# A change to a kernel

A Trainium2 kernel in raw Bass. Each change is traced through the code before it is run; then its result is given, and at the end why.

## The inputs

From the reference program:

~~~python
kernel_name = 'mk_hybrid_d1_jaxref_r8_5ee010'
~~~

The reference program's inputs, by name, type and shape:

~~~text
L0_attn_a_tokens: float32 [8, 256, 128]
L0_attn_a_Wq: float32 [128, 256]
L0_attn_a_Wkv: float32 [128, 1280]
L0_attn_a_Wout: float32 [1024, 128]
L0_attn_b_W: float32 [32, 128]
L0_attn_b_b: float32 [32]
L0_ffn_gate_w: float32 [32, 128]
L0_ffn_expert_gate: float32 [32, 64, 128]
L0_ffn_expert_up: float32 [32, 64, 128]
L0_ffn_expert_down: float32 [32, 128, 64]
L0_ffn_shared_gate_w: float32 [64, 128]
L0_ffn_shared_up_w: float32 [64, 128]
L0_ffn_shared_down_w: float32 [128, 64]
~~~

## The kernel

This version passes the check below. Parts that the changes do not touch are left out, as marked.

~~~python
from contextlib import ExitStack
import numpy as np
import concourse.bass as bass
from concourse import mybir
F32 = mybir.dt.float32
F32R = mybir.dt.float32r
I32 = mybir.dt.int32
ALU = mybir.AluOpType
ACT = mybir.ActivationFunctionType
AX = mybir.AxisListType
P = 128
B, L, D = 8, 256, 128
# ... lines 13 to 17 left out
NG = H // HG
NS = B * NG
E, I, TOPK, NGRP, TOPG = 32, 64, 8, 8, 4
EPG = E // NGRP
K = 32
CT = 4
# ... lines 24 to 26 left out
NE = E // 2
# ... lines 28 to 42 left out
WG0, WU0, WD0, WS0 = 0, NE * P, 2 * NE * P, 3 * NE * P
WF = WS0 + P
WSD = WF
PIECES = 32
STAGES = 6
PC = WF // PIECES
S0, O0 = 0, 4
W2, W0, W1 = 5, 6, 7
# ... lines 51 to 56 left out
        return self.by_name[name]
class Turns:
    def __init__(self):
        self.at = {}
        self.count = {MB: 0, W2: 0, W0: 0, W1: 0}
    def add(self, bank, *job):
        self.count[bank] += 1
        self.at[job] = (bank, self.count[bank])
def attention_turns(turns):
    order = [("xT", 0)]
    def coming(n, *names):
        return list(names) if n < B else []
    def late(q, *names):
        return list(names) if q >= 0 else []
    order += [("v", 0, t, k) for t in range(2) for k in range(2)] + [("qk", 0, 0), ("qk", 0, 1), ("g", 0, 0), ("g", 0, 1)]
    order += [("g", 0, j) for j in range(2, NQ)] + [("xT", 1)]
    for b in range(B):
        n, q, r = b + 1, b - 1, b - 2
# ... lines 75 to 90 stand in the diff
        if u + 1 < NU:
            turns.add(MB, "px", u + 1)
            turns.add(MB, "pl", u + 1)
            if u == 0:
                turns.add(MB, "pt", u + 1)
        if u:
            turns.add(MB, "fo", u - 1)
        if 2 <= u < NC + 2:
            turns.add(W1, "mx", u - 2)
            turns.add(W1, "ml", u - 2)
        if u and u + 1 < NU:
            turns.add(W1, "pt", u + 1)
        if 2 <= u < NC + 2:
            turns.add(W1, "mb", u - 2)
            turns.add(MB, "mu", u - 2)
            turns.add(W1, "mo", u - 2)
        if u == NU:
            turns.add(W1, "fo_b", NU - 1)
        if u + 1 < NU:
            turns.add(MB, "pc", u + 1)
def up_banks():
    at, last = {}, {}
# ... lines 113 to 122 left out
def hybrid_layer(nc, x_in, wa_in, wo_in, wb_in, bb_in, gw_in, wf_in, sd_in, band, wdram, out):
    turns = Turns()
    attention_turns(turns)
    expert_turns(turns)
    up_bank = up_banks()
    with ExitStack() as ctx:
        def sb(name, shape, dt=F32):
            return ctx.enter_context(nc.sbuf_tensor(name, shape, dt))
# ... lines 131 to 140 left out
        wfh = sb("wfh", [P, WF + P], F32R)
        wfl = sb("wfl", [P, WF + P], F32R)
# ... lines 143 to 150 left out
        rstd = sb("rstd", [P, CT])
        nmean = sb("nmean", [P, CT])
        shift = sb("shift", [P, CT])
        xnp = sb("xnp", [P, CT, P])
        x32 = sb("x32", [P, CH])
        fxh0 = sb("fxh0", [P, CH], F32R)
        fxl0 = sb("fxl0", [P, CH], F32R)
        th0 = sb("th0", [P, CT * E])
        sc = sb("sc", [P, CT * E])
        gs = sb("gs", [P, CT, NGRP + TOPG])
        g8 = sb("g8", [P, CT, 8])
        gr = sb("gr", [P, CT, 8])
        gm = sb("gm", [P, CT, NGRP + TOPG])
        gsel = sb("gsel", [P, CT * NGRP])
        ms = sb("ms", [P, CT, E])
        m8 = sb("m8", [P, CT, 8])
        mr = sb("mr", [P, CT, E])
        ws = sb("ws", [P, CT])
# ... lines 169 to 174 stand in the diff
        Z = Sems(ctx, nc, "full0 full5 full6 full7 free0 free5 free6 free7")
        ld = Sems(ctx, nc, "in_x0 in_x in_wv0 in_wv1 in_wq in_wp in_wo in_wf0 in_wf1 in_wf2 in_wf3 in_wf4 in_wf5 in_sd in_gw in_wb in_bb zeroed")
        cs = Sems(ctx, nc, "id0 id half rid ind0 ind rm rf sel fpad zero sel1 sdz wah wal wph wpl wfh wfl sdh sdl")
        A = Sems(ctx, nc, "stats mv ve rstd xn xTh vraw sqv n2v n2q nm nm_v rr vi vc0 vc vp S relu a av Oc sqO "
                          "sr sr_half n th nmx rec f1 ff fhi f")
        F = Sems(ctx, nc, "p_stats p_mv p_ve p_nm p_rstd p_sh p_xn p_x32 p_xl p_th p_sc p_gs p_g8 p_gr p_gm p_gsel p_ms p_m8 p_mr "
                          "p_ws p_wsel p_winv p_comb wput bc0 bc1 bc2 bc3 bc4 bc5 G U silu t h hh hl hl_last hls dn oT oT_b")
        M = Sems(ctx, nc, "m_stats m_mv m_ve m_nm m_rstd m_sh m_xn m_mx m_ls m_e m_es m_er m_w m_put m_get m_bs2")
        fin_out = ctx.enter_context(nc.semaphore("out_written"))
        def full(*job):
            bank, k = turns.at[job]
            return Z(f"full{bank}"), k
        def freed(*job):
            bank, k = turns.at[job]
            return Z(f"free{bank}"), k
        def bank_of(*job):
            return turns.at[job][0]
        def free_of(*job):
            return Z(f"free{turns.at[job][0]}")
        with ExitStack() as att:
            def ab(name, shape, dt=F32):
                return att.enter_context(nc.sbuf_tensor(name, shape, dt))
            wah = ab("wah", [P, WA], F32R)
            wal = ab("wal", [P, WA], F32R)
            xTh = ab("xTh", [P, L], F32R)
# ... lines 200 to 206 stand in the diff
            aT = ab("aT", [P, 2, HG, 2 * L])
            Osb = ab("Osb", [P, 2, NG, 2 * L])
            sqO = ab("sqO", [P, NG, 2 * L])
            OTs = ab("OTs", [P, NG, 2 * L])
            n2T = ab("n2T", [P, L])
            n2 = ab("n2", [P, 3, 2, 3 * H])
            nm = ab("nm", [P, 3, 2, 3 * H])
            rr = ab("rr", [P, 3, 2, 2 * H])
            vi = ab("vi", [P, 2, H])
            vc = ab("vc", [P, 2, H])
            n2o = ab("n2o", [P, 2, H])
            sr = ab("sr", [P, 2, H])
            nn = ab("nn", [P, 2, H])
            nmx = ab("nmx", [P, 2, H])
            rec = ab("rec", [P, 2, H])
            f1 = ab("f1", [P, 2, H])
            th = ab("th", [P, 2, H])
            ff = ab("ff", [P, 2, H])
            FT = ab("FT", [P, L], F32R)
            xnA = ab("xnA", [P, 2, P])
            stA = ab("stA", [P, 2, 6])
            mvA = ab("mvA", [P, 2, 2])
            veA = ab("veA", [P, 2])
            rsA = ab("rsA", [P, 2])
# ... lines 231 to 278 left out
        def _(sp):
# ... lines 280 to 289 left out
            def weight_piece(k):
                after(sp, cs("wfl"), k - STAGES + 1)
                sp.dma_start(wfs[:, k % STAGES, :], wf_in[:, k * PC:(k + 1) * PC]).then_inc(ld(f"in_wf{k % STAGES}"), 16)
            for k in range(STAGES):
# ... lines 294 to 297 left out
            for k in range(STAGES, PIECES):
                weight_piece(k)
            def spread_weights(u):
                sp.wait_ge(*freed("pc", u))
# ... lines 302 to 313 left out
                for k in range(len(PARTS) - 1):
                    a, b = PARTS[k], PARTS[k + 1]
                    if u == 0 and b == NE:
                        sp.wait_ge(cs("wfl"), PIECES)
# ... lines 318 to 335 left out
        def _(pool):
# ... lines 337 to 345 left out
            def inverse_deviation(r):
                pool.wait_ge(A("mv"), 2 * (r + 1))
                after(pool, A("xn"), 2 * r)
                g.tensor_scalar(veA[:, :], mvA[:, :, 1], LN_EPS, None, ALU.add).then_inc(A("ve"), 1)
# ... lines 350 to 369 left out
            def output_norms(q):
                pool.wait_ge(*freed("nt", q))
# ... lines 372 to 376 left out
            def last_output_norms(it):
                q = B - 1
                pool.wait_ge(*freed("nt", q))
# ... lines 380 to 387 left out
            def prep_deviation(u):
                pool.wait_ge(F("p_mv"), CT * (u + 1))
                after(pool, F("p_xn"), CT * u)
                g.tensor_scalar(ve[:, :], mv[:, :, 1], LN_EPS, None, ALU.add).then_inc(F("p_ve"), 1)
                g.tensor_scalar(nmean[:, :], mv[:, :, 0], -1.0, None, ALU.mult).then_inc(F("p_nm"), 1)
                pool.wait_ge(F("p_ve"), u + 1)
                g.tensor_tensor(rstd[:, :], ve[:, :], half[:, 1:2].to_broadcast([P, CT]), ALU.pow).then_inc(F("p_rstd"), 1)
                pool.wait_ge(F("p_nm"), u + 1)
                pool.wait_ge(F("p_rstd"), u + 1)
                g.tensor_tensor(shift[:, :], nmean[:, :], rstd[:, :], ALU.mult).then_inc(F("p_sh"), 1)
            def prep_low(u):
                pool.wait_ge(*freed("px", u))
# ... lines 400 to 404 left out
            for k, (name, cols) in enumerate(FIRST_WEIGHTS[2:]):
                pool.wait_ge(ld(name), 16)
                g.tensor_copy(wah[:, cols], wa[:, cols]).then_inc(cs("wph"), 1)
                pool.wait_ge(cs("wph"), k + 1)
                g.tensor_tensor(wal[:, cols], wa[:, cols], wah[:, cols].bitcast(F32), ALU.subtract).then_inc(cs("wpl"), 1)
            first_powers(0)
            inverse_deviation(1)
            first_powers(1)
            pool.wait_ge(A("rr"), 2)
            pool.wait_ge(A("vi"), 2)
            g.tensor_tensor(vc[:, 1, :], vi[:, 1, :], rr[:, 0, 1, H:2 * H], ALU.mult).then_inc(A("vc"), 2)
            scale_values(0, 1)
            for b in range(B):
                if b + 2 < B:
                    inverse_deviation(b + 2)
                if b:
                    output_norms(b - 1)
                if b + 1 < B:
                    for t in range(2):
                        value_scales(b + 1, t)
                        scale_values(b + 1, t)
# ... lines 426 to 431 stand in the diff
                after(pool, M("m_xn"), CT * c)
                g.tensor_scalar(mve[:, :], mmv[:, :, 1], LN_EPS, None, ALU.add).then_inc(M("m_ve"), 1)
                g.tensor_scalar(mnmean[:, :], mmv[:, :, 0], -1.0, None, ALU.mult).then_inc(M("m_nm"), 1)
                pool.wait_ge(M("m_ve"), c + 1)
                g.tensor_tensor(mrstd[:, :], mve[:, :], half[:, 1:2].to_broadcast([P, CT]), ALU.pow).then_inc(M("m_rstd"), 1)
                pool.wait_ge(M("m_nm"), c + 1)
                pool.wait_ge(M("m_rstd"), c + 1)
                g.tensor_tensor(mshift[:, :], mnmean[:, :], mrstd[:, :], ALU.mult).then_inc(M("m_sh"), 1)
            def hidden_low(u, p):
                n = pair(u, p)
                pool.wait_ge(F("hh"), n + 1)
                after(pool, F("dn"), n - RING + 1)
                g.tensor_tensor(hl[:, n % RING, :], hb[:, n % RING, :], hh[:, n % RING, :].bitcast(F32),
                                ALU.subtract).then_inc(F("hl"), 1)
# ... lines 446 to 453 stand in the diff
                        last_output_norms(1)
                    if u == 0 and p == 6:
                        last_output_scales()
                    if p == (3 if u else 4) and u + 1 < NU:
                        prep_low(u + 1)
                    if p == 12 and 1 <= u <= NC:
                        mix_deviation(u - 1)
                    if p == 14 and u + 2 < NU:
                        prep_deviation(u + 2)
        @block.scalar
        def _(act):
            s = nc.scalar
            def first_weights_high(k):
                name, cols = FIRST_WEIGHTS[k]
                act.wait_ge(ld(name), 16)
                s.activation(wah[:, cols], wa[:, cols], ACT.Copy).then_inc(cs("wah"), 1)
            first_weights_high(0)
            first_weights_high(1)
# ... lines 472 to 494 left out
            def relu(i):
                if i >= NS:
# ... lines 497 to 501 left out
            def keep_output(i):
# ... lines 503 to 507 left out
                if b >= 1:
                    act.wait_ge(*full("nb", b - 1))
                s.activation(sqO[:, g, :], PS[:, O0, :], ACT.Square).then_inc(A("sqO"), 1)
            def keep_norms(q):
                act.wait_ge(*full("nb", q))
                if q:
                    act.wait_ge(*full("nt", q - 1))
                s.activation(n2T[:, :], PS[:, bank_of("nb", q), 0:L], ACT.Copy).then_inc(free_of("nb", q), 1)
            def keep_factors(q):
                act.wait_ge(*full("ft", q))
                if q:
                    act.wait_ge(*full("F", q - 1, NG - 1))
                s.activation(FT[:, :], PS[:, bank_of("ft", q), 0:L], ACT.Copy).then_inc(free_of("ft", q), 1)
# ... lines 521 to 523 left out
            def weight_high(k):
                act.wait_ge(ld(f"in_wf{k % STAGES}"), 16 * (k // STAGES + 1))
                s.activation(wfh[:, k * PC:(k + 1) * PC], wfs[:, k % STAGES, :], ACT.Copy).then_inc(cs("wfh"), 1)
            def prep_normalise(u, tiles=range(CT)):
                act.wait_ge(F("p_sh"), u + 1)
                if u:
                    act.wait_ge(*full("px", u - 1))
                for t in tiles:
                    s.activation(xnp[:, t, :], Xt((u % NC) * CT + t), ACT.Identity, bias=shift[:, t:t + 1],
                                 scale=rstd[:, t:t + 1]).then_inc(F("p_xn"), 1)
            def prep_tokens(u):
                act.wait_ge(*full("px", u))
# ... lines 536 to 538 left out
                s.activation(x32[:, :], PS[:, bank_of("px", u), :], ACT.Copy).then_inc(F("p_x32"), 1)
                s.activation(fxh[u % 2][:, :], PS[:, bank_of("px", u), :], ACT.Copy).then_inc(free_of("px", u), 1)
# ... lines 541 to 551 left out
            def prep_weights(u):
                act.wait_ge(*full("pc", u))
                after(act, F("wput"), 16 * CT * u)
                s.activation(wTs[:, :], PS[:, bank_of("pc", u), 0:P], ACT.Copy).then_inc(free_of("pc", u), 1)
# ... lines 556 to 570 left out
            for b in range(B):
                n, q = b + 1, b - 1
                more, last = n < B, b == B - 1
                relu(NG * b + 1)
                if last:
                    prep_scores(0)
                if more:
                    square_pairs(n, 0)
                    square_pairs(n, 1)
                keep_output(NG * b)
                if more:
                    keep_values(n, 0, 0)
                    keep_values(n, 0, 1)
                if b:
                    keep_norms(q)
                weight_high(NG * b)
                relu(NG * b + 2)
                if more:
                    keep_values(n, 1, 0)
                    keep_values(n, 1, 1)
                    square_values(n, 0)
                keep_output(NG * b + 1)
                weight_high(NG * b + 1)
# ... lines 594 to 600 stand in the diff
                    keep_group(n, 0)
                    keep_group(n, 1)
# ... lines 603 to 616 stand in the diff
                    act.wait_ge(ld("in_sd"), 32)
                    s.activation(wfh[:, WSD:WSD + P], sdr[:, :], ACT.Copy).then_inc(cs("sdh"), 1)
                if b == B - 3:
                    prep_normalise(0)
                if b == B - 2:
                    prep_keep_logits(0)
            def gate(u, p):
                n = pair(u, p)
                act.wait_ge(F("G"), n + 1)
                rows = P if p < NE else I
                after(act, F("h"), n - 1)
                s.activation(sil[0:rows, n % 2, :], PS[0:rows, G0 + n % 2, :], ACT.Silu).then_inc(F("silu"), 1)
            def hidden_high(u, p):
                n = pair(u, p)
                act.wait_ge(F("h"), n + 1)
                if p < NE:
                    after(act, F("dn"), n - RING + 1)
                    s.activation(hh[:, n % RING, :], hb[:, n % RING, :], ACT.Copy).then_inc(F("hh"), 1)
# ... lines 635 to 664 left out
            def mix_exp(c):
                act.wait_ge(M("m_ls"), c + 1)
                after(act, M("m_w"), c)
                s.activation(ee[:, :, :], ls[:, :, :], ACT.Exp).then_inc(M("m_e"), 1)
            def mix_band(c):
                act.wait_ge(*full("mb", c))
                if c:
                    act.wait_ge(*full("mo", c - 1))
                s.activation(bs1[:, :, :], PS[:, bank_of("mb", c), :].rearrange("p (t l) -> p t l", t=CT),
                             ACT.Copy).then_inc(free_of("mb", c), 1)
            for u in range(NU):
                first = u == 0
                for p in range(NP):
                    if p == LAG - 1 and u:
                        keep_sum(u - 1)
                    gate(u, p)
                    if p:
                        hidden_high(u, p - 1)
# ... lines 683 to 692 stand in the diff
                            keep_factors(B - 1)
                    if 2 <= u < NC + 2 and p == 0:
                        mix_tokens(u - 2)
                    if u + 1 < NU:
                        if p in (0, 1) and not first:
                            prep_normalise(u + 1, range(p * CT // 2, (p + 1) * CT // 2))
                        if p == (3 if first else 2):
                            prep_tokens(u + 1)
                        if p == (5 if first else 4):
                            prep_keep_logits(u + 1)
                        if p == (6 if first else 5):
                            prep_scores(u + 1)
                        if p == (15 if first else 13):
                            prep_weights(u + 1)
                    if 2 <= u < NC + 2:
                        if p == 3:
                            mix_exp(u - 2)
                        if p == 5:
# ... lines 711 to 726 left out
        def _(dve):
# ... lines 728 to 756 left out
            def value_norms(n, t):
                dve.wait_ge(A("sqv"), 2 * n + t + 1)
                v_.tensor_reduce(n2[:, n % 3, t, 2 * H:3 * H], sqv[:, :].rearrange("p (h d) -> p h d", d=DV),
                                 AX.X, ALU.add).then_inc(A("n2v"), 1)
            def pair_norms(n, t):
                dve.wait_ge(*freed("qk", n, t))
                v_.tensor_reduce(n2[:, n % 3, t, 0:2 * H], sqqk[:, t, :].rearrange("p (h d) -> p h d", d=DK),
                                 AX.X, ALU.add).then_inc(A("n2q"), 1)
# ... lines 765 to 770 left out
            def squares(i):
                if i >= NS:
                    return
                for f in range(2):
                    dve.wait_ge(A("relu"), 2 * i + f + 1)
                    after(dve, A("av"), i - 1)
                    v_.scalar_tensor_tensor(aT[:, i % 2, 2 * f:2 * f + 2, :], PS[:, S0 + 2 * f:S0 + 2 * f + 2, :], 0.0,
                                            rl[:, f, :, :], ALU.max, ALU.mult).then_inc(A("a"), 1)
            def gather_norms(q):
                dve.wait_ge(*full("nt", q))
                after(dve, A("sr"), q)
                n2i = PS[:, bank_of("nt", q), 0:2 * P].rearrange("p (i c x) -> p i c x", i=2, c=NG)
                v_.tensor_copy(n2o[:, :, :].rearrange("p i (c x) -> p i c x", c=NG), n2i[:, :, :, 0:HG]).then_inc(
                    free_of("nt", q), 1)
            def output_factors(q):
# ... lines 786 to 795 left out
                if q:
                    dve.wait_ge(*full("ft", q - 1))
# ... lines 798 to 808 left out
                v_.tensor_tensor(OTs[:, g, :], Osb[:, q % 2, g, :], PS[:, bank_of("F", q, g), :],
                                 ALU.mult).then_inc(free_of("F", q, g), 1)
            def add_attention(q, it):
                dve.wait_ge(*full("y", q, it))
                v_.tensor_tensor(Xt(2 * q + it), Xt(2 * q + it), PS[:, bank_of("y", q, it), 0:P], ALU.add).then_inc(
                    free_of("y", q, it), 1)
            def weight_low(k):
                dve.wait_ge(cs("wfh"), k + 1)
                v_.tensor_tensor(wfl[:, k * PC:(k + 1) * PC], wfs[:, k % STAGES, :], wfh[:, k * PC:(k + 1) * PC].bitcast(F32),
                                 ALU.subtract).then_inc(cs("wfl"), 1)
            def prep_stats(u):
                if u < NC:
                    dve.wait_ge(*freed("y", 2 * u + 1, 1))
                else:
                    dve.wait_ge(*freed("mo", u - NC))
                for t in range(CT):
                    v_.bn_stats(stats[:, t, :], Xt((u % NC) * CT + t)).then_inc(F("p_stats"), 1)
                after(dve, F("p_sh"), u)
                dve.wait_ge(F("p_stats"), CT * (u + 1))
                for t in range(CT):
                    v_.bn_aggr(mv[:, t, :], stats[:, t, :]).then_inc(F("p_mv"), 1)
            def group_scores(u):
                dve.wait_ge(F("p_sc"), u + 1)
                v_.tensor_reduce(gs[:, :, 0:NGRP], sc[:, :].rearrange("p (t g e) -> p t g e", t=CT, e=EPG), AX.X,
                                 ALU.add).then_inc(F("p_gs"), 1)
# ... lines 834 to 853 left out
            def choose_experts(u):
# ... lines 855 to 857 left out
                v_.tensor_reduce(ws[:, :], m8[:, :, :], AX.X, ALU.add).then_inc(F("p_ws"), 1)
            def combine(u):
# ... lines 860 to 865 left out
                if u:
                    dve.wait_ge(*full("pc", u - 1))
# ... lines 868 to 873 left out
            v_.memset(wfl[I:P, WSD:WSD + P].bitcast(F32), 0.0).then_inc(cs("sdz"), 1)
# ... lines 875 to 903 left out
            first_value_floor(0)
            token_stats(1)
            for t in range(2):
                pair_norms(0, t)
                first_pair_floor(t)
            value_norms(0, 1)
            first_value_floor(1)
            normalise(1)
            squares(0)
            tokens_low(1)
            first_scale_values()
            dve.wait_ge(cs("sel1"), 2)
            dve.wait_ge(cs("fpad"), 1)
            for b in range(B):
                n, q, r = b + 1, b - 1, b - 2
                more, last = n < B, b == B - 1
                if r >= 0:
                    scale_output(r, 2)
# ... lines 922 to 927 stand in the diff
                    pair_norms(n, 1)
                if n + 1 < B:
                    normalise(n + 1)
                if last:
# ... lines 932 to 953 stand in the diff
                if more:
                    value_norms(n, 1)
# ... lines 956 to 963 stand in the diff
                if b == 0:
                    dve.wait_ge(cs("sdh"), 1)
                    v_.tensor_tensor(wfl[0:I, WSD:WSD + P], sdr[0:I, :], wfh[0:I, WSD:WSD + P].bitcast(F32),
# ... lines 967 to 976 stand in the diff
                if p < NE:
                    bank = up_bank[u, p][0]
                    dve.wait_ge(F("U"), u * NE + p + 1)
                    v_.tensor_tensor(PS[:, bank, :], sil[:, n % 2, :], PS[:, bank, :], ALU.mult).then_inc(F("t"), 1)
                    dve.wait_ge(F("t"), u * NE + p + 1)
                    part = next(k for k in range(len(PARTS) - 1) if p < PARTS[k + 1])
                    dve.wait_ge(F(f"bc{part}"), 32 * (u + 1))
                    after(dve, *low_of(n - RING))
                    v_.tensor_tensor(hb[:, n % RING, :], PS[:, bank, :], wbc[u % 2][:, p, :], ALU.mult).then_inc(F("h"), 1)
                else:
                    after(dve, *low_of(n - RING))
                    v_.tensor_tensor(hb[0:I, n % RING, :], sil[0:I, n % 2, :], PS[I:P, G0 + n % 2, :],
                                     ALU.mult).then_inc(F("h"), 1)
            def shared_low(u):
                dve.wait_ge(F("hh"), pair(u, NE) + 1)
                v_.tensor_tensor(hhs[I:P, :], hb[0:I, pair(u, NE) % RING, :], hhs[0:I, :].bitcast(F32),
                                 ALU.subtract).then_inc(F("hls"), 1)
            def add_experts(u):
                c = u % NC
                dve.wait_ge(*full("fo", u))
                v_.tensor_tensor(Xt(c * CT, CT), Xt(c * CT, CT), PS[:, bank_of("fo", u), :], ALU.add).then_inc(
# ... lines 998 to 1006 left out
            def mix_logits(c):
                dve.wait_ge(*full("ml", c))
                v_.tensor_tensor(lb[:, :, :], PS[:, bank_of("ml", c), 0:CT * K].rearrange("p (t k) -> p t k", t=CT),
                                 bb[:, :].unsqueeze(1).to_broadcast([P, CT, K]), ALU.add).then_inc(free_of("ml", c), 1)
# ... lines 1011 to 1015 left out
                                 ALU.subtract).then_inc(M("m_ls"), 1)
            def mix_weights(c):
                dve.wait_ge(M("m_e"), c + 1)
                v_.tensor_reduce(es[:, :], ee[:, :, :], AX.X, ALU.add).then_inc(M("m_es"), 1)
                dve.wait_ge(M("m_es"), c + 1)
                v_.reciprocal(er[:, :], es[:, :]).then_inc(M("m_er"), 1)
                dve.wait_ge(M("m_er"), c + 1)
                after(dve, M("m_put"), 16 * CT * (c - 1))
                v_.tensor_tensor(wS[:, c % 2, :, :], ee[:, :, :], er[:, :].unsqueeze(2).to_broadcast([P, CT, K]),
                                 ALU.mult).then_inc(M("m_w"), 1)
            def mix_halo(c):
                dve.wait_ge(*full("mu", c))
                if c:
                    dve.wait_ge(*full("mo", c - 1))
                v_.tensor_copy(bs2[:, :, :], PS[0:K, bank_of("mu", c), 0:CT // 2 * P].rearrange("p (t l) -> p t l", l=P)).then_inc(
                    free_of("mu", c), 1)
            def add_mix(c):
                dve.wait_ge(*full("mo", c))
                v_.tensor_tensor(Xt(c * CT, CT), Xt(c * CT, CT), PS[:, bank_of("mo", c), :], ALU.add).then_inc(
# ... lines 1035 to 1040 stand in the diff
                    hidden(u, p)
# ... lines 1042 to 1050 stand in the diff
                        if p == 12:
                            scale_output(B - 1, 0)
                            scale_output(B - 1, 1)
# ... lines 1054 to 1061 stand in the diff
                    if 2 <= u < NC + 2:
                        if p == 2:
                            mix_logits(u - 2)
                        if p == 4:
                            mix_weights(u - 2)
                        if p == 10:
                            mix_halo(u - 2)
                        if p == 12:
                            add_mix(u - 2)
                    if u + 1 < NU:
                        if p == (7 if first else 6):
                            group_scores(u + 1)
                        if p == (8 if first else 7):
                            choose_groups(u + 1)
                        if p == (9 if first else 8):
                            mask_scores(u + 1)
                        if p == (10 if first else 9):
                            choose_experts(u + 1)
                        if p == (12 if first else 10):
# ... lines 1081 to 1085 left out
                    if p == 14 and u + 2 < NU:
                        prep_stats(u + 2)
# ... lines 1088 to 1095 left out
            v_.tensor_tensor(Xt(NT - CT, h), Xt(NT - CT, h), PS[:, bank_of("fo", NU - 1), 0:h * P], ALU.add).then_inc(
                free_of("fo", NU - 1), 1)
            dve.wait_ge(*full("fo_b", NU - 1))
            v_.tensor_tensor(Xt(NT - h, h), Xt(NT - h, h), PS[:, bank_of("fo_b", NU - 1), 0:h * P], ALU.add).then_inc(
                free_of("fo_b", NU - 1), 1)
        @block.tensor
        def _(pe):
# ... lines 1103 to 1108 left out
            filled = {MB: 0, W2: 0, W0: 0, W1: 0}
            def turn(*job):
                bank, k = turns.at[job]
                filled[bank] += 1
                assert filled[bank] == k, (job, bank, k, filled[bank])
# ... lines 1114 to 1137 left out
            def score(i):
                if i >= NS:
# ... lines 1140 to 1165 left out
            def norms(q):
                pe.wait_ge(A("sqO"), NG * (q + 1))
                bank, done = turn("nb", q)
# ... lines 1169 to 1173 left out
            def transpose_norms(q):
                pe.wait_ge(*freed("nb", q))
                bank, done = turn("nt", q)
# ... lines 1177 to 1179 left out
            def transpose_factors(q):
                pe.wait_ge(A("f"), q + 1)
                bank, done = turn("ft", q)
# ... lines 1183 to 1185 left out
            def spread_factors(q, pair_of_groups):
                pe.wait_ge(*freed("ft", q))
                groups = (2 * pair_of_groups, 2 * pair_of_groups + 1)
                turns_of = [turn("F", q, g) for g in groups]
                for s in range(2):
                    for g, (bank, done) in zip(groups, turns_of):
                        rows = slice(SLOT * g, SLOT * (g + 1))
                        last = mm(PS[:, bank, s * L:(s + 1) * L], sel[rows, s, :], FT[rows, :], True, True)
                        if s == 1:
                            last.then_inc(done, 1)
            def project(q, it):
                for g in range(NG):
                    pe.wait_ge(*freed("F", q, g))
                bank, done = turn("y", q, it)
                nk = H * DV // P
                for k in range(nk):
                    last = mm(PS[:, bank, 0:P], OTs[:, k // 2, (k % 2) * L + it * P:(k % 2) * L + (it + 1) * P], wout[:, k, :],
                              k == 0, k == nk - 1)
                last.then_inc(done, 1)
            def prep_transpose(u):
                pe.wait_ge(F("p_xn"), CT * (u + 1))
                bank, done = turn("px", u)
# ... lines 1208 to 1220 left out
            def prep_combine(u):
                pe.wait_ge(F("p_comb"), u + 1)
                bank, done = turn("pc", u)
                nc.tensor.transpose(PS[:, bank, 0:P], comb[:, :, :].rearrange("p t e -> p (t e)"), ident[:, :]).then_inc(done, 1)
# ... lines 1225 to 1250 left out
            for b in range(B):
                n, q, r = b + 1, b - 1, b - 2
                more, last_batch = n < B, b == B - 1
                if b != 2:
                    score(NG * b + 1)
                if r >= 0:
                    spread_factors(r, 1)
                if last_batch:
                    prep_turn_logits(0)
                if more:
                    pe.wait_ge(*freed("xT", n))
                    pairs(n, 0)
                    pairs(n, 1)
                attend(NG * b)
                if more:
                    values(n, 0, 0)
                    values(n, 0, 1)
                if b:
                    norms(q)
                score(NG * b + 2)
                if more:
                    values(n, 1, 0)
                if b:
                    transpose_norms(q)
                if more:
                    values(n, 1, 1)
# ... lines 1277 to 1284 stand in the diff
                if more:
                    group(n, 0)
                    group(n, 1)
# ... lines 1288 to 1307 stand in the diff
                after(pe, F("silu"), n - 1)
# ... lines 1309 to 1317 stand in the diff
                if used is not None:
                    pe.wait_ge(F("h"), used + 1)
                if u == 0 and p == 1:
# ... lines 1321 to 1326 stand in the diff
                n = pair(u, p)
                pe.wait_ge(*low_of(n))
                if p == 0:
                    after(pe, F("oT"), u)
# ... lines 1331 to 1336 stand in the diff
                else:
                    cols = slice(WSD, WSD + P)
                    mm(PS[:, D0, :], wfh[:, cols], hhs[:, :], False, False)
                    mm(PS[:, D0, :], wfl[:, cols], hhs[:, :], False, True).then_inc(F("dn"), 1)
            def transpose_sum(u):
                pe.wait_ge(F("oT"), u + 1)
                bank, done = turn("fo", u)
                for t in range(CT):
                    last = nc.tensor.transpose(PS[:, bank, t * P:(t + 1) * P], oT[:, t * P:(t + 1) * P], ident[:, :])
                last.then_inc(done, 1)
            def mix_transpose(c):
                pe.wait_ge(M("m_xn"), CT * (c + 1))
                bank, done = turn("mx", c)
                for t in range(CT):
                    last = nc.tensor.transpose(PS[:, bank, t * P:(t + 1) * P], xnm[:, c % 2, t, :], ident[:, :])
                last.then_inc(done, 1)
            def mix_logits(c):
                pe.wait_ge(*freed("mx", c))
# ... lines 1355 to 1359 left out
                pe.wait_ge(M("m_get"), 16 * (c + 1))
                bank, done = turn("mb", c)
                for t in range(CT):
                    last = nc.tensor.transpose(PS[:, bank, t * P:(t + 1) * P], band4[:, t, 0:P], ident[:, :])
                last.then_inc(done, 1)
            def mix_halo(c):
                bank, done = turn("mu", c)
                for j in range(CT // 2):
                    last = nc.tensor.transpose(PS[0:K, bank, j * P:(j + 1) * P], band4[:, 2 * j, P:BW], ident[:, :])
                last.then_inc(done, 1)
            def mix_apply(c):
                pe.wait_ge(*freed("mb", c))
                pe.wait_ge(*freed("mu", c))
                bank, done = turn("mo", c)
                for t in range(CT):
                    o = PS[:, bank, t * P:(t + 1) * P]
                    last = mm(o, bs1[:, t, :], xnm[:, c % 2, t, :], True, t % 2 == 1)
                    if t % 2 == 0:
# ... lines 1378 to 1384 stand in the diff
            for u in range(NU):
                pe.wait_ge(F("p_xl"), u + 1)
                first = u == 0
                for p in range(NP):
                    n = pair(u, p)
                    if n >= LAG and p != LAG:
                        down(*divmod(n - LAG, NP))
                    gate_up(u, p)
                    if p == LAG:
# ... lines 1394 to 1406 stand in the diff
                        if p == 12:
                            spread_factors(B - 1, 0)
                        if p == 14:
                            spread_factors(B - 1, 1)
                        if p == 16:
                            project(B - 1, 0)
                            project(B - 1, 1)
                    if 2 <= u < NC + 2 and p == 0:
                        mix_transpose(u - 2)
                    if u + 1 < NU:
                        if p == (3 if first else 2):
                            prep_transpose(u + 1)
                        if p == (5 if first else 4):
                            prep_logits(u + 1)
                        if p == (6 if first else 5):
                            prep_turn_logits(u + 1)
                        if p == (14 if first else 12):
                            prep_combine(u + 1)
# ... lines 1425 to 1436 left out
            for job, ready, count, first in (("fo", F("oT"), NU, 0), ("fo_b", F("oT_b"), 1, CT // 2)):
                pe.wait_ge(ready, count)
                bank, done = turn(job, NU - 1)
# ... lines 1440 to 1486 left out
~~~

## The check

Each version is built for the chip and then run in the instruction-level simulator with its race detector on. The run must end, and the outputs must be finite and agree with the reference within bounds. A version can fail by a data race, a semaphore race, a deadlock, NaN or inf, wrong values, a read of memory that it has not written, or a refusal by the build. The simulator fills memory that was never written with NaN and refuses most reads of bytes that still belong to an earlier tile.

## Change 1, to the kernel above

~~~diff
--- before.py
+++ after.py
@@ -75,16 +75,20 @@
         order += late(r, ("F", r, 2), ("F", r, 3)) + ([("pt", 0)] if b == B - 1 else [])
         order += coming(n, ("qk", n, 0), ("qk", n, 1), ("v", n, 0, 0), ("v", n, 0, 1)) + late(q, ("nb", q))
         order += coming(n, ("v", n, 1, 0)) + late(q, ("nt", q)) + coming(n, ("v", n, 1, 1))
-        order += ([("px", 0)] if b == B - 2 else []) + ([("pc", 0)] if b == B - 1 else []) + late(r, ("y", r, 0))
+        order += ([("px", 0)] if b == B - 2 else []) + late(r, ("y", r, 0))
+        if b == B - 1:
+            order += [("pc", 0), ("y", r, 1), ("ft", q), ("F", q, 0), ("F", q, 1)]
+            break
         order += coming(n, ("g", n, 0), ("g", n, 1), ("g", n, 2))
         order += coming(n + 1, ("xT", n + 1)) + late(q, ("ft", q)) + late(r, ("y", r, 1))
         order += ([("pl", 0)] if b == B - 2 else []) + late(q, ("F", q, 0), ("F", q, 1))
     for k, job in enumerate(order):
         turns.add((W0, W1, W2)[k % 3], *job)
     r, q = B - 2, B - 1
-    order = [("F", r, 2), ("F", r, 3), ("nb", q), ("y", r, 0), ("nt", q), ("y", r, 1), ("ft", q)]
-    order += [("F", q, g) for g in range(NG)] + [("y", q, 0), ("y", q, 1)]
-    for k, job in enumerate(order):
+    for bank, job in ((W0, ("F", r, 2)), (W1, ("F", r, 3)), (W2, ("nb", q)), (W0, ("y", r, 0)), (W1, ("nt", q)),
+                      (W0, ("y", r, 1)), (W1, ("ft", q))):
+        turns.add(bank, *job)
+    for k, job in enumerate([("F", q, g) for g in range(NG)] + [("y", q, 0), ("y", q, 1)]):
         turns.add((W0, W1)[k % 2], *job)
 def expert_turns(turns):
     for u in range(NU + 1):
@@ -169,6 +173,7 @@
         winv = sb("winv", [P, CT])
         wsel = sb("wsel", [P, CT, E])
         comb = sb("comb", [P, CT, E])
+        wfs = sb("wfs", [P, STAGES, PC])
         lT = sb("lT", [P, P])
         wTs = sb("wTs", [P, P])
         PS = ctx.enter_context(nc.psum_tensor("PS", [P, 8, 512], F32))
@@ -200,7 +205,6 @@
             xTl = ab("xTl", [P, L], F32R)
             sqqk = ab("sqqk", [P, 2, 2 * QK])
             sqv = ab("sqv", [P, H * DV])
-            wfs = ab("wfs", [P, STAGES, PC])
             v = ab("v", [P, 2, 2, H * DV])
             qk = ab("qk", [P, NQ, 2 * L])
             rl = ab("rl", [P, 2, 2, 2 * L])
@@ -426,6 +430,7 @@
                 if b == B - 4:
                     prep_deviation(0)
                 if b == B - 2:
+                    prep_deviation(1)
                     prep_low(0)
             def mix_deviation(c):
                 pool.wait_ge(M("m_mv"), CT * (c + 1))
@@ -446,8 +451,6 @@
             for u in range(NU):
                 for p in range(NE if u < NU - 1 else NE - 1):
                     hidden_low(u, p)
-                    if u == 0 and p == 0:
-                        prep_deviation(1)
                     if u == 0 and p == 2:
                         last_output_norms(0)
                     if u == 0 and p == 5:
@@ -594,7 +597,7 @@
                 if b == B - 2:
                     prep_tokens(0)
                 if last:
-                    prep_weights(0)
+                    prep_normalise(1, range(0, CT // 2))
                 relu(NG * b + 3)
                 if more:
                     square_values(n, 1)
@@ -603,14 +606,19 @@
                 keep_output(NG * b + 2)
                 if more:
                     keep_group(n, 2)
+                if last:
+                    prep_weights(0)
                 if b:
                     tanh_norms(q)
                 weight_high(NG * b + 2)
                 relu(NG * b + 4)
                 if n + 1 < B:
                     tokens_high(n + 1)
+                if last:
+                    prep_normalise(1, range(CT // 2, CT))
+                    keep_factors(q)
                 keep_output(NG * b + 3)
-                if b:
+                if b and not last:
                     keep_factors(q)
                 weight_high(NG * b + 3)
                 if b == 0:
@@ -683,10 +691,8 @@
                     elif u:
                         hidden_high(u - 1, NE)
                     if first:
-                        if p == 0:
+                        if p == 1:
                             keep_norms(B - 1)
-                        if p == 2:
-                            prep_normalise(1)
                         if p == 8:
                             tanh_norms(B - 1)
                         if p == 11:
@@ -922,6 +928,8 @@
                     scale_output(r, 3)
                 if n + 1 < B:
                     token_stats(n + 1)
+                if b == B - 2:
+                    prep_stats(1)
                 squares(NG * b + 1)
                 if more:
                     pair_norms(n, 0)
@@ -932,22 +940,20 @@
                     group_scores(0)
                     choose_groups(0)
                     mask_scores(0)
+                if b:
+                    if not last:
+                        for k in range(NG * q, NG * b):
+                            weight_low(k)
+                    gather_norms(q)
+                squares(NG * b + 2)
+                if last:
                     choose_experts(0)
                     combine(0)
-                if b:
-                    for k in range(NG * q, NG * b):
-                        weight_low(k)
-                    gather_norms(q)
-                if last:
-                    weight_low(NG * b)
-                squares(NG * b + 2)
                 if more:
                     value_norms(n, 0)
                     clear_norms(n, 0)
                 if b == B - 4:
                     prep_stats(0)
-                if last:
-                    weight_low(NG * b + 1)
                 if r >= 0:
                     add_attention(r, 0)
                 squares(NG * b + 3)
@@ -956,8 +962,6 @@
                     clear_norms(n, 1)
                 if b:
                     output_factors(q)
-                if last:
-                    weight_low(NG * b + 2)
                 squares(NG * b + 4)
                 if n + 1 < B:
                     tokens_low(n + 1)
@@ -967,10 +971,12 @@
                                      ALU.subtract).then_inc(cs("sdl"), 1)
                 if r >= 0:
                     add_attention(r, 1)
+                if last:
+                    for k in range(NG * q, NG * b + 3):
+                        weight_low(k)
                 if b:
                     scale_output(q, 0)
                     scale_output(q, 1)
-            weight_low(NS - 1)
             def hidden(u, p):
                 n = pair(u, p)
                 dve.wait_ge(F("silu"), n + 1)
@@ -1035,6 +1041,7 @@
                     free_of("mo", c), 1)
             scale_output(B - 2, 2)
             scale_output(B - 2, 3)
+            weight_low(NS - 1)
             for u in range(NU):
                 first = u == 0
                 for p in range(NP):
@@ -1042,9 +1049,7 @@
                     if p == 0 and u:
                         shared_low(u - 1)
                     if first:
-                        if p == 0:
-                            prep_stats(1)
-                        if p == 2:
+                        if p == 3:
                             gather_norms(B - 1)
                         if p == 8:
                             output_factors(B - 1)
@@ -1054,8 +1059,8 @@
                         if p == 14:
                             scale_output(B - 1, 2)
                             scale_output(B - 1, 3)
-                        if p in (1, 3):
-                            add_attention(B - 2, p // 2)
+                        if p in (2, 4):
+                            add_attention(B - 2, p // 2 - 1)
                         if p == 16:
                             add_attention(B - 1, 0)
                             add_attention(B - 1, 1)
@@ -1277,8 +1282,6 @@
                 attend(NG * b + 1)
                 if b == B - 2:
                     prep_transpose(0)
-                if last_batch:
-                    prep_combine(0)
                 if r >= 0:
                     project(r, 0)
                 score(NG * b + 3)
@@ -1288,20 +1291,26 @@
                 attend(NG * b + 2)
                 if more:
                     group(n, 2)
+                if last_batch:
+                    prep_combine(0)
+                    project(r, 1)
                 score(NG * b + 4)
                 if n + 1 < B:
                     transpose_tokens(n + 1)
                 attend(NG * b + 3)
                 if b:
                     transpose_factors(q)
-                if r >= 0:
+                if r >= 0 and more:
                     project(r, 1)
                 if b == B - 2:
                     prep_logits(0)
                 if b == 1:
                     score(NG * n + 1)
-                if b:
+                if b and more:
                     spread_factors(q, 0)
+            def lows_through(u, column):
+                if u == 0:
+                    pe.wait_ge(cs("wfl"), column // PC + 1)
             def gate_up(u, p):
                 n = pair(u, p)
                 xh_, xl_ = fxh[u % 2][:, :], fxl[u % 2][:, :]
@@ -1309,9 +1318,11 @@
                 if n >= 2 and (n - 2) % NP == NE:
                     pe.wait_ge(F("h"), n - 1)
                 if p == NE:
+                    lows_through(u, WS0 + P - 1)
                     cols = slice(WS0, WS0 + P)
                     split3(PS[:, G0 + n % 2, :], wfh[:, cols], wfl[:, cols], xh_, xl_).then_inc(F("G"), 1)
                     return
+                lows_through(u, WG0 + (p + 1) * P - 1)
                 cols = slice(WG0 + p * P, WG0 + (p + 1) * P)
                 split3(PS[:, G0 + n % 2, :], wfh[:, cols], wfl[:, cols], xh_, xl_).then_inc(F("G"), 1)
                 bank, used = up_bank[u, p]
@@ -1321,6 +1332,7 @@
                     pe.wait_ge(A("sqO"), NS)
                 if bank == W0 and used is None:
                     pe.wait_ge(Z(f"free{W0}"), turns.count[W0])
+                lows_through(u, WU0 + (p + 1) * P - 1)
                 cols = slice(WU0 + p * P, WU0 + (p + 1) * P)
                 split3(PS[:, bank, :], wfh[:, cols], wfl[:, cols], xh_, xl_).then_inc(F("U"), 1)
             def down(u, p):
@@ -1331,6 +1343,7 @@
                     if u == 0:
                         pe.wait_ge(Z(f"free{W2}"), turns.count[W2])
                 if p < NE:
+                    lows_through(u, WD0 + (p + 1) * P - 1)
                     cols = slice(WD0 + p * P, WD0 + (p + 1) * P)
                     split3(PS[:, D0, :], wfh[:, cols], wfl[:, cols], hh[:, n % RING, :], hl[:, n % RING, :],
                            start=p == 0, stop=False).then_inc(F("dn"), 1)
@@ -1378,7 +1391,6 @@
                         last = mm(o, bs2[:, t // 2, :], xnm[0:K, c % 2, t + 1, :], False, True)
                 last.then_inc(done, 1)
             pe.wait_ge(A("a"), 2 * NS)
-            pe.wait_ge(cs("wfl"), PIECES)
             pe.wait_ge(cs("sdl"), 1)
             pe.wait_ge(cs("sdz"), 1)
             pe.wait_ge(ld("in_wb"), 16)
@@ -1394,13 +1406,15 @@
                         down(u, 0)
                     if first:
                         if p == 0:
+                            spread_factors(B - 2, 0)
+                        if p == 1:
                             spread_factors(B - 2, 1)
                             norms(B - 1)
-                        if p == 1:
+                        if p == 2:
                             project(B - 2, 0)
-                        if p == 2:
+                        if p == 3:
                             transpose_norms(B - 1)
-                        if p == 3:
+                        if p == 4:
                             project(B - 2, 1)
                         if p == 11:
                             transpose_factors(B - 1)
~~~

### Trace

1. The hunks in order.
 - `attention_turns`: the b=7 order becomes F(5,2), F(5,3), pt0, nb6, nt6, y(5,0), pc0, y(5,1), ft6, F(6,0), F(6,1), then `break`. The first seven tail jobs get explicit banks, with nb7 on W2.
 - `wfs` moves from `att` to the outer scope.
 - Pool: `prep_deviation(1)` moves to b=6.
 - ACT: `prep_normalise(1)` is split into b=7, and `prep_weights(0)`, `keep_factors(6)` and `keep_norms(7)` move.
 - DVE: `prep_stats(1)` moves to b=6, lows 24..30 to the end of b=7, and low 31 behind `scale_output(6,3)`. `combine(0)`, gather and the adds move.
 - PE: `prep_combine(0)`, `project(5,1)` and `spread_factors(6,0)` move. The blanket `wfl >= 32` wait becomes `lows_through`.

2. Turn order. `turn` asserts PE's issue order per bank. At b=7 PE issues F(5,2..3), pt0, nb6, nt6, y(5,0), pc0, y(5,1), ft6. Then u=0 gives F(6,0..1) at p=0, F(6,2..3) and nb7 at p=1, y(6,0) at p=2, nt7 at p=3, y(6,1) at p=4, ft7 at p=11, F(7,*) at p=12 and 14, and y(7,*) at p=16. On W0 the tail is F(6,2), y(6,0), y(6,1), F(7,0), F(7,2), y(7,0). On W1 it is F(6,3), nt7, ft7, F(7,1), F(7,3), y(7,1). Both orders match. At u=0 `expert_turns` adds nothing to W1, so pt2 in u=1 follows y(7,1).

3. Who frees each bank at b=7? The banks cycle by three. y(5,0) follows pt0, which is consumed for ACT's scores. pc0 follows nb6, freed by `keep_norms(6)`. y(5,1) follows nt6, freed by `gather_norms(6)`, before `squares(30)` on DVE. ft6 follows y(5,0), freed by `add_attention(5,0)` before `squares(31)`. F(6,0) follows pc0, freed by `prep_weights(0)`. F(6,1) follows y(5,1), added before low 24. No release stands behind its own consumer.

4. Does the weight ring deadlock? `weight_piece(k)` waits for `wfl >= k-5`. Lows 20..23 run at b=6, so `wfl` is 24 and pieces 28 and 29 can load. ACT `weight_high(30)` needs piece 30, which needs `wfl >= 25`, that is low 24 at the end of DVE's b=7. Before low 24 DVE needs relu 31, `tanh_norms(6)` for `output_factors(6)`, and y(5,1). ACT issues relu 31 and `tanh_norms(6)` before high 30. PE's `project(5,1)` follows attend(30) and pc0, needing nothing from ACT past that point. So low 24 runs, then piece 30, high 30 and low 30. High 31 needs `wfl >= 26`, met by low 25.

5. ACT `keep_factors(6)` now stands before `keep_output(31)`. ft6 comes after attend(31) on PE. attend(31) needs squares 31 and bank O0 released by `keep_output(30)`, which is earlier on ACT. `f` needs `tanh_norms(6)`, also earlier. The swap makes no cycle.

6. DVE waits for F(6,0) before the expert loop. PE supplies it after gate_up(0,0). That call asks column 127, 127//196+1 = 1, and column 2175, which gives 12; DVE's lows 0..30 stand before that wait, so both are met. DVE then waits for F(6,2) and F(6,3) before low 31. PE supplies them at p=1 after gate_up(0,1), whose U column 2303 also gives 12. Its `sqO >= NS` needs only `keep_output(31)`. A demand for 32 there would have hung, but none is made before p=15 or 16.

7. `lows_through` counts. PC = 6272/32 = 196. Gate p=15: 2047 gives 11. Up p=15: 4095 gives 21. Down p=0: 4223 gives 22; down p=15: 6143 gives 32. Shared: 6271 gives 32. `wfl` rises in DVE order, and every low waits for its `wfh` piece, so both halves are covered. The WSD columns retain `sdl` and `sdz`.

8. What else did the removed `wfl >= 32` order? It implied `keep_output(31)` and all reads of `wfs`. Banks S0..S0+3 remain guarded by `A("a") >= 2*NS`, and squares itself waits for relu. O0 keeps `sqO >= NS`. For aliased buffers, `G >= 1` comes from a matmul after attend(31) on PE; the Trainium skill's TensorE page says matmuls start and complete in program order, so v and aT reads are finished. `wfs` is no longer aliased, so its late read by low 31 cannot meet an expert write.

9. Does moving `wfs` shift aliases dangerously? With `wfs` allocated ahead of `att`, wah through sqv move up 4704 bytes, while v onwards stay. Expert buffers presumably move up too, so something formerly over `wfs` may lie over v. The last `wbc` part waits for `cs("wfl") >= PIECES`; low 31 follows high 31, which follows `keep_output(31)` and hence attend(31), so v is free by that wait. The other expert allocations are in left-out lines, so neither their overlap nor the total can be formed. This stays open.

10. Chunk 1 preparation. `prep_stats(1)` at b=6 waits for y(3,1), added at b=5, and reads tiles 4..7. `bn_aggr` waits for `p_sh >= 1`, from Pool b=4. `prep_deviation(1)` waits for `p_mv >= 8` and `p_xn >= 4`, the latter from `prep_normalise(0)` at ACT b=5. So rstd and shift are not overwritten under their readers. `prep_normalise(1, ...)` waits for `p_sh >= 2` and px0 full, protecting `xnp`. Two halves give `p_xn` = 8, as `prep_transpose(1)` expects. `prep_stats(2)` at p=14 finds `p_sh` at 2.

11. nb7 on W2. PE writes it at p=1; ACT `keep_norms(7)` at p=1 follows `hidden_high(0,0)`, which needs h=1. DVE reaches `hidden(0,0)` after F(6,3), supplied earlier in PE's p=1. `down(0,0)` waits for `turns.count[W2]`, which includes nb7. It comes at p=LAG, so LAG of at least 2 is needed; LAG is left out, though its use as a pipeline depth suggests this.

12. Norm chain. nt7 at PE p=3 needs nb7 freed. DVE gathers at p=3 after `hidden(0,3)`, and PE's gate_up(0,3) precedes nt7. Pool blocks at p=2 in `last_output_norms(0)` after `hidden_low(0,2)`; `hidden(0,3)` can need at most an earlier pair's low, so it proceeds. DVE adds y(6,0) at p=2 and y(6,1) at p=4, the trips in which PE projects them. W0's first up use waits for its whole count, y(7,0) included; its place in `up_banks` is unseen, but the last W0 job was at p=16 before as well.

13. Weighing. The printed lines show no certain fault. The riskiest access is low 31 reading `wfs` while experts have begun, closed by the outer allocation together with `lows_through`. The residual risk is a shifted alias or the unseen LAG. The forecast is that the version should pass.

Verdict before the run: it passes the check (chance of passing: 77 in 100).

### Result

The version passed the check. It also gave the right result on a Trainium2 chip.

## Why change 1 passed

A near version failed with a data race:

~~~text
RaceCondition: Single-core race (core 0)
WRITE(sil) without proper synchronization with prior op READ(wfs) which is DVE instruction #357, but this WRITE is only synchronized with DVE instructions through #353.
Prior Instruction I-3748 : DVE TensorTensor wait:S[wfh]>=30 out=[dt.float32r@wfl_set+5684:[[6400, 128], [1, 196]]] in=[dt.float32@wfs_set+980:[[1176, 128], [1, 196]], dt.float32@wfh_set+5684:[[6400, 128], [1, 196]]] op=AluOpType.subtract  update:S[wfl]++1
Current Instruction I-1841 : ACT Activation wait:S[G]>=1 out=[dt.float32@sil_set:[[1024, 128], [1, 512]]] in=[dt.float32@PS_set+512:[[4096, 128], [1, 512]], 0, 1, 0] func=ActivationFunctionType.Silu  update:S[silu]++1
~~~

From that version to this one:

~~~diff
--- before.py
+++ after.py
@@ -174,4 +174,5 @@
         wsel = sb("wsel", [P, CT, E])
         comb = sb("comb", [P, CT, E])
+        wfs = sb("wfs", [P, STAGES, PC])
         lT = sb("lT", [P, P])
         wTs = sb("wTs", [P, P])
@@ -205,5 +206,4 @@
             sqqk = ab("sqqk", [P, 2, 2 * QK])
             sqv = ab("sqv", [P, H * DV])
-            wfs = ab("wfs", [P, STAGES, PC])
             v = ab("v", [P, 2, 2, H * DV])
             qk = ab("qk", [P, NQ, 2 * L])
~~~

The easiest place to break is the reuse of attention memory by expert buffers. The change drops `pe.wait_ge(cs("wfl"), PIECES)` ahead of the expert matmuls. That wait had made `G >= 1` imply that every `weight_low` had finished reading `wfs`. Now `lows_through(u, WG0 + (p + 1) * P - 1)` asks only `wfl >= 1` for the first gate.

In the near version `wfs = ab("wfs", ...)` still lay in the attention scope. The message names the pair. The DVE instruction I-3748 waits for `wfh>=30` and reads `wfs_set+980`. That is slot 5 = 29 % 6, and 29 * 196 = 5684 in `wfl`, so it is `weight_low(29)`. The ACT instruction I-1841, the `Silu` with `wait:S[G]>=1`, writes `sil` over those bytes.

ACT was synchronised only through #353. Four lows earlier is `weight_low(25)`, likely known through piece 31, which waits for `wfl >= 26` before `weight_high(31)`.

The only differing lines move the allocation to `wfs = sb("wfs", [P, STAGES, PC])`, outside the reused region, so no expert buffer shares it. The rule comes from the message and the code: a write to reused bytes must be ordered after their last read. Matmuls still need their own weights, and `lows_through` covers each highest column outside the WSD columns, which retain `sdl` and `sdz`.

The trace in hindsight. The forecast was right. Step 8 decided it: it saw that the removed wait had also ordered all reads of `wfs`, and closed this with the outer allocation. It did not name `sil`, the writer in the message. Recounted: PC = 6272/32 = 196; the first up demands 2175//196+1 = 12; the last down 6143//196+1 = 32; `wfs` is 6*196*4 = 4704 bytes. Step 9's shifted-alias doubt rested on left-out allocations, and step 11's LAG on a guess. The pass settles both for the checker: it found no alias race and no hang. The chip run gave the right result, which shows no failure there but does not by itself prove the ordering.

To carry over. When a blanket wait before a phase is split into per-slice waits, list every buffer whose reads it also ordered. Any such buffer in a region the next phase reuses needs its own ordering or an allocation outside that region.
